# A change to a kernel

A Trainium2 kernel in raw Bass. Each change is traced through the code before it is run; then its result is given, and at the end why.

## The inputs

From the reference program:

~~~python
kernel_name = 'mk_gnn_ffn_d1_gnn_r8_d37eb0'
~~~

The reference program's inputs, by name, type and shape:

~~~text
x: float32 [6250, 256]
src: int32 [100000]
dst: int32 [100000]
L0_gnn_W1: float32 [512, 256]
L0_gnn_g1: float32 [512]
L0_gnn_b1: float32 [512]
L0_gnn_W2: float32 [256, 512]
L0_gnn_g2: float32 [256]
L0_gnn_b2: float32 [256]
L0_ffn_W1: float32 [256, 1024]
L0_ffn_b1: float32 [1024]
L0_ffn_Wg: float32 [1024, 8]
L0_ffn_bg: float32 [8]
L0_ffn_Wd: float32 [8, 1024, 256]
L0_ffn_bd: float32 [8, 256]
~~~

## The kernel

This version passes the check below. Parts that the changes do not touch are left out, as marked.

~~~python
from contextlib import ExitStack
import concourse.bass as bass
from concourse import mybir
F32, F16, I32, F32R = mybir.dt.float32, mybir.dt.float16, mybir.dt.int32, mybir.dt.float32r
I16, U8 = mybir.dt.int16, mybir.dt.uint8
ACT = mybir.ActivationFunctionType
ALU = mybir.AluOpType
AX = mybir.AxisListType
P = 128
N, C, IC, HID, NEXP, NE = 6250, 256, 512, 1024, 8, 100000
EPS = 1e-5
NT = -(-N // P)
NP_ = NT * P
LAST = N - (NT - 1) * P
KC, KI, KH = C // P, IC // P, HID // P
WIN = 5
# ... lines 17 to 22 left out
NADJ = max(DENSE)
NG = NT - DENSE[0]
NBUILT = NT - NADJ
HALF = 64
WJ = -(-HALF // WIN)
WP = NADJ * P // HALF
# ... lines 29 to 56 left out
NABS = KH * NEXP // 2
NITEM = NABS + XITEMS + W1ITEMS + WDITEMS
RAWR, PARTR = 4, 3
def gnn_ffn_kernel(nc, x, src, dst, w1t, g1, b1, w2t, g2, b2, fw1, fb1, fwg, fbg, fwd, fbd, out, upto=99):
    with ExitStack() as ctx:
        m = Names()
        m.sem = lambda name: ctx.enter_context(nc.semaphore(name))
# ... lines 64 to 80 left out
        m.at = at
        m.r1, m.r2, m.r3, m.r4, m.r5 = R1, R2, R3, R4, R5
# ... lines 83 to 94 left out
        m.ring_at = m.ff_at + 36864
        assert m.ring_at + 24576 <= R5 + 2 * WJ * WP * 4
        m.rows = at("rows", m.rows_at, [P, NT, RW], F32)
        m.w1 = at("fw1_parts", m.ff_at, [P, W1ITEMS, 2, 512], F16)
        m.end = END
        take = Place(m, R5)
# ... lines 101 to 105 left out
        m.id32 = small("id32", [P], F32)
# ... lines 107 to 143 left out
        m.ps = ctx.enter_context(nc.psum_tensor("ps", [P, 8, 512], F32))
        m.src_pad = nc.dram_tensor("src_pad", [EPAD], I32, kind="Internal").ap()
        m.dst_pad = nc.dram_tensor("dst_pad", [EPAD], I32, kind="Internal").ap()
        m.packed = nc.dram_tensor("packed", [EPAD], I32, kind="Internal").ap()
        m.edge_rows = nc.dram_tensor("edge_rows", [NROWS, P], I32, kind="Internal").ap()
        m.xn_dram = nc.dram_tensor("xn_dram", [NP_, 2 * C], F16, kind="Internal").ap()
        m.w1_dram = nc.dram_tensor("w1_dram", [W1ITEMS, P, 2 * 512], F16, kind="Internal").ap()
        m.wd_dram = nc.dram_tensor("wd_dram", [WDITEMS, P, 2 * 512], F16, kind="Internal").ap()
# ... lines 152 to 162 left out
        lead = prepare(nc, m, args)
# ... lines 164 to 179 left out
        self.m, self.next = m, start
# ... lines 181 to 196 left out
        last = dve.scalar_tensor_tensor(y, t, 1.5, y, ALU.add, ALU.mult)
# ... lines 198 to 202 left out
def prepare(nc, m, a):
    HP = EROWS
    NH = EW // P
# ... lines 206 to 212 left out
    at = lambda name, off, shape, dt: m.at(name, off, shape, dt)
# ... lines 214 to 218 left out
    take = Place(m, m.r3 + 37632)
# ... lines 220 to 224 left out
    take = Place(m, m.work)
    nodes, nodes16 = take("nodes", [P, NT], F32), take("nodes16", [P, NT], F32)
    rowf, rowi = take("nrowf", [P, NT], F32), take("nrowi", [P, NT], I32)
    cnt, first = take("cnt", [P, NT], F32), take("first", [P, NT + 1], F32)
    tri, ones16, hist = take("tri", [P, P], F16), take("ones16", [P, P], F16), take("hist", [P, NT], F16)
    step, lastrow = take("step", [P, P], F32), take("lastrow", [1, P], F32)
# ... lines 231 to 243 left out
    S = m.short_sem
    s_pad, s_dst, s_src, s_low, s_words, s_packed, s_rows, s_kept = (S("a_" + n) for n in ("pad", "dst", "src", "low", "words", "packed", "rows", "kept"))
# ... lines 246 to 260 left out
    def sync(sp):
        for pad, src, sem in ((dst_i, a.dst, s_dst), (src_i, a.src, s_src)):
            sp.dma_start(pad[0:FULL, :], src[0:FULL * EW].rearrange("(p n) -> p n", n=EW)).then_inc(sem, 16)
        sp.wait_ge(s_pad, 2)
        for pad, src, sem in ((dst_i, a.dst, s_dst), (src_i, a.src, s_src)):
            sp.dma_start(pad[FULL:FULL + 1, :], src[FULL * EW:(FULL + 1) * EW].rearrange("(p n) -> p n", n=EW)).then_inc(sem, 16)
            sp.dma_start(pad[FULL + 1:FULL + 2, 0:NE - (FULL + 1) * EW],
                         src[(FULL + 1) * EW:NE].rearrange("(p n) -> p n", p=1)).then_inc(sem, 16)
        sp.wait_ge(s_words, 2)
        sp.dma_start(m.packed.rearrange("(p n) -> p n", n=EW), words[:, :]).then_inc(s_packed, 16)
        sp.wait_ge(s_packed, 16)
        sp.wait_ge(s_xa, 16 * 3)
        sp.wait_ge(s_xb, 16 * 4)
        sp.dma_start(m.edge_rows, bass.AP(m.packed.tensor, 0, [[ROW, NROWS], [1, P]])).then_inc(s_rows, 16)
        sp.dma_start(m.dst_pad.rearrange("(p n) -> p n", n=EW), dst_i[:, :]).then_inc(s_kept, 16)
        sp.dma_start(m.src_pad.rearrange("(p n) -> p n", n=EW), src_i[:, :]).then_inc(s_kept, 16)
        scales[0](nc, sp)
        with nc.allow_non_contiguous_dma("batch norm's parameters to partitions"):
            for to, par in ((m.bn_g1, a.g1), (m.bn_b1, a.b1), (m.bn_g2, a.g2), (m.bn_b2, a.b2)):
                sp.dma_start(to[:, :], par.rearrange("(f p) -> p f", p=P)).then_inc(s_par, 16)
        for t0, t1 in STORES:
            sp.wait_ge(s_lo, t1)
            store_table(sp, m, m.table1, t0, t1, s_out)
        sp.wait_ge(s_par, 64)
        sp.wait_ge(s_kept, 32)
    def scalar(act):
        act.wait_ge(s_dst, 48)
        act.wait_ge(s_src, 48)
        for i in range(6):
            if i == 2:
                act.wait_ge(s_packed, 16)
            act.dma_start(m.x[:, 8 * i:8 * i + 8, :], a.x[1024 * i:1024 * (i + 1), :].rearrange("(t p) c -> p t c", p=P)
                          ).then_inc(s_xa if i < 3 else s_xb, 16)
        act.wait_ge(s_xtail, 1)
        act.dma_start(m.x[:LAST, NT - 1, :], a.x[(NT - 1) * P:N, :]).then_inc(s_xb, 16)
        act.wait_ge(s_shift, 1)
        for i in range(NT):
            act.activation(m.x[:, i, :], m.x[:, i, :], ACT.Identity, bias=shift[:, i:i + 1], scale=m.rstd[:, i:i + 1]).then_inc(s_xn, 1)
        act.wait_ge(s_edges, 16 * WJ)
        act.activation(lowf[:, :, :], bytes_of(edges[:, :, :])[:, :, :, 0], ACT.Copy).then_inc(s_lowf, 1)
        for b in range(NB):
            n = min(8, 2 * WJ - 8 * b)
            act.wait_ge(s_keyt, b + 1)
            act.activation(flat[:, 8 * b:8 * b + n, :], m.ps[:, KBANK[b], 0:n * WP].rearrange("e (k p) -> e k p", p=WP), ACT.Copy).then_inc(s_keys, 1)
        for n in range(BEFORE):
            keep_built(act, m, n)
        act.wait_ge(s_bs, 1)
        act.activation(m.bstart[:, :], m.ps[:, 6, 0:NT + 1], ACT.Copy).then_inc(s_bs, 1)
        act.wait_ge(s_xn, NT)
        act.wait_ge(s_kept, 32)
        act.wait_ge(scales[4], 1)
        act.wait_ge(s_scale, 1)
        for i in range(NT):
            act.activation(m.table1[:, i, :C], m.x[:, i, :], ACT.Copy, scale=scale[:, i:i + 1]).then_inc(s_hi, 1)
        act.wait_ge(s_lT, 1)
        act.activation(m.gloc[:, :, :].rearrange("p g j -> p (g j)"), m.ps[:, 5, 0:NL], ACT.Copy).then_inc(s_gl, 1)
        for n in range(BEFORE, GPB):
            keep_built(act, m, n)
# ... lines 319 to 427 left out
    def vector(dve):
# ... lines 429 to 444 left out
        wide = lambda k, n: head_f[:, k, :].unsqueeze(2).to_broadcast([HP, NH, n])
# ... lines 446 to 481 left out
        for s in range(2):
            half = slice(HALF * s, HALF * (s + 1))
# ... lines 484 to 543 left out
    lead = Names()
    lead.sync, lead.scalar, lead.gpsimd, lead.tensor, lead.vector = sync, scalar, gpsimd, tensor, vector
    lead.s_lo = s_lo
# ... lines 547 to 564 left out
    order, at, extra = [], [], list(range(NBUILT, NG))
# ... lines 566 to 580 left out
def window(w):
    half, j = divmod(w, WJ)
    return half, j, min(WIN, HALF - WIN * j)
def aggregate_tensors(m):
    a = Names()
    take = Place(m, m.work)
# ... lines 587 to 589 left out
    take = Place(m, x_at)
# ... lines 591 to 595 left out
    a.at, a.at_i, a.blk_i = take("x_at", [P, 1], F32), take("x_at_i", [1, 1], I32), take("x_blk_i", [1, 1], I32)
    a.cnt, a.cnt_i, a.end = take("x_cnt", [P, NT], F32), take("x_cnt_i", [P, NT], I32), take("x_end", [P, 2, NT], F32)
    a.first, a.sel, a.pick = take("x_first", [P, NT], F32), take("x_sel", [P, NT], F32), take("x_pick", [P, NT], F32)
    a.tmp = m.tmp_d
    a.raw, a.parts, a.xshift = take("cv_raw", [P, RAWR, 512], F32), m.at("cv_parts", m.r5, [P, PARTR, 1024], F16), a.pick
# ... lines 601 to 605 left out
    S = m.sem
# ... lines 607 to 617 left out
def convert(m, a, args):
    parts = lambda n: a.parts[:, (n - NABS) % PARTR, :]
# ... lines 620 to 629 left out
    def load(sp, n):
# ... lines 631 to 636 left out
        if what == "abs":
            k, q = divmod(i, NEXP // 2)
            from_, to = args.fwd[2 * q:2 * q + 2, k * P:(k + 1) * P, :].rearrange("e p c -> p e c"), raw(n).rearrange("p (e c) -> p e c", c=C)
        elif what == "x":
            if i < XITEMS - 1:
                from_, to = args.x[2 * i * P:2 * (i + 1) * P, :].rearrange("(t p) c -> p t c", p=P), raw(n).rearrange("p (t c) -> p t c", c=C)
            else:
                sp.wait_ge(a.s_zero, 2)
                from_, to = args.x[(NT - 1) * P:N, :], raw(n)[:LAST, 0:C]
        elif what == "w1":
            k, half = divmod(i, 2)
            from_, to = args.fw1[k * P:(k + 1) * P, half * 512:(half + 1) * 512], raw(n)
        else:
            e, k = divmod(i, KH // 2)
            from_, to = args.fwd[e, 2 * k * P:2 * (k + 1) * P, :].rearrange("(t p) c -> p t c", p=P), raw(n).rearrange("p (t c) -> p t c", c=C)
        sp.dma_start(to, from_).then_inc(a.s_raw[n % RAWR], 16)
    def store(sp, n):
# ... lines 654 to 657 left out
        if what == "x":
            k = min(2, NT - 2 * i)
            to = m.xn_dram[2 * i * P:(2 * i + k) * P, :].rearrange("(t p) c -> p t c", p=P)
            from_ = parts(n)[:, 0:512 * k].rearrange("p (t c) -> p t c", c=512)
        else:
            to, from_ = (m.w1_dram if what == "w1" else m.wd_dram)[i, :, :], parts(n)
# ... lines 664 to 718 left out
    def first(dve):
        dve.scalar_tensor_tensor(a.xshift[:, :], m.mean[:, :], -1.0, m.rstd[:, :], ALU.mult, ALU.mult).then_inc(a.s_zero, 1)
    return load, store, high, low, first
def one_hots(dve, m, n):
# ... lines 723 to 726 left out
    for i in range(2):
        half, j, _ = window(2 * g + i)
        w = 2 * (k - NBUILT) + half
        dve.tensor_scalar(a.oh_r[:, n % OHR, i, :], m.iota_r[:, :], m.keyrem[:, 1, j, w:w + 1], None, ALU.is_equal)
        last = dve.tensor_scalar(a.oh_k[:, n % OHR, i, :], m.iota_k[:, :], m.keyrem[:, 0, j, w:w + 1], None, ALU.is_equal)
# ... lines 732 to 737 left out
    at = 0
    for i in range(2):
        keys = window(2 * g + i)[2] * NT
        last = pe.matmul(m.ps[:, n % 3, at:at + keys], a.oh_r[:, n % OHR, i, :], a.oh_k[:, n % OHR, i, 0:keys],
                         start=True, stop=True)
        at += keys
    last.then_inc(a.s_build, 1)
def keep_built(act, m, n):
# ... lines 746 to 750 left out
    half, j, first = window(2 * g)
    d0, wide = half * HALF + WIN * j, first + window(2 * g + 1)[2]
# ... lines 753 to 759 left out
def aggregate(nc, m, args, second, table, agg, dis, lead=None):
# ... lines 761 to 779 left out
    def again(eng, before, each, after=None):
# ... lines 781 to 847 left out
    def v_again(dve):
        def before():
# ... lines 850 to 867 left out
            for k in range(6):
                of, to, by = a.end[:, k % 2, :], a.end[:, 1 - k % 2, :], 1 << k
# ... lines 870 to 875 left out
        def each(it):
# ... lines 877 to 975 left out
    def t_again(pe):
        def each(it):
# ... lines 978 to 1034 left out
    def p_again(pool):
        def each(it):
# ... lines 1037 to 1067 left out
    def s_again(sp):
        def each(it):
            sp.wait_ge(a.x_at, it + 1)
            sp.sem_inc(a.x_seen, 1)
            at = sp.value_load(a.at_i[0:1, 0:1], min_val=0, max_val=NE)
            for to, pad in ((a.src, m.src_pad), (a.dst, m.dst_pad)):
                sp.dma_start(to[:, :], pad[bass.ds(at, XT * P)].rearrange("(p j) -> p j", j=XT)).then_inc(a.x_idx, 16)
# ... lines 1075 to 1111 left out
def linear(nc, m, a):
    take = Place(m, m.work)
# ... lines 1114 to 1120 left out
    take = Place(m, m.r4)
# ... lines 1122 to 1125 left out
    S = m.middle_sem
# ... lines 1127 to 1155 left out
    with nc.Block() as block:
# ... lines 1157 to 1167 left out
        def _(pool):
# ... lines 1169 to 1172 left out
            pool.tensor_tensor(w2_lo[:, :, :], raw2[:, :, :], w2_hi[:, :, :].bitcast(F32), ALU.subtract).then_inc(s_w2lo, 1)
            for sem in m.early:
                pool.sem_clear(sem)
# ... lines 1176 to 1178 left out
            def step(i, q, k, n):
                if n is None or n >= HR:
                    pool.wait_ge(s_r, k + 2)
                    pool.wait_ge(s_mm2, i + (1 + 2 - HR))
                else:
                    pool.wait_ge(s_r, n // 2 + 1)
                pool.tensor_copy(four(h_hi, q), h_all[:, :, :, bass.ds(i * P, P)]).then_inc(s_hhi, 1)
            walk2(pool, step)
        @block.vector
        def _(dve):
# ... lines 1189 to 1191 left out
            def w_low(q):
                f0, f1 = HALVES[q]
                dve.wait_ge(s_whi, q + 1)
                dve.tensor_tensor(w_lo[:, :, f0:f1], raw[:, :, f0:f1], w_hi[:, :, f0:f1].bitcast(F32), ALU.subtract).then_inc(s_wlo, 1)
            def low(s, par):
                dve.wait_ge(s_uhi, s + 1)
                dve.tensor_tensor(u_lo[:, par, :, :], m.agg1[:, :, cols1(s)], u_hi[:, par, :, :].bitcast(F32),
                                  ALU.subtract).then_inc(s_ulo, 1)
# ... lines 1200 to 1226 left out
            dve.tensor_tensor(m.aff_b1[:, :], m.bn_b1[:, :], tmp[:, :], ALU.subtract).then_inc(s_aff, 1)
# ... lines 1228 to 1233 left out
            dve.sem_inc(s_tlo, 4)
            def split(i, q, n):
# ... lines 1236 to 1238 left out
                dve.tensor_tensor(four(h_lo, q), h_all[:, :, :, bass.ds(i * P, P)], four(h_hi, q).bitcast(F32), ALU.subtract).then_inc(s_split, 1)
            def table_low(i, bank):
                dve.wait_ge(s_thi, i + 1)
                dve.scalar_tensor_tensor(m.table2[:, bass.ds(i, 1), C:].rearrange("p a c -> p (a c)"), m.ps[:, bank, 0:C],
                                         m.dis2[:, bass.ds(i, 1)], m.table2[:, bass.ds(i, 1), :C].rearrange("p a c -> p (a c)"),
                                         ALU.mult, ALU.subtract).then_inc(s_tlo, 1)
# ... lines 1245 to 1253 left out
        def _(act):
            act.sem_inc(s_h, 4)
            act.wait_ge(s_raw, 16)
            def w_high(q):
                f0, f1 = HALVES[q]
                act.activation(w_hi[:, :, f0:f1], raw[:, :, f0:f1], ACT.Copy).then_inc(s_whi, 1)
            def high(s, par):
                act.wait_ge(s_mm, 2 * s + 2)
                act.activation(u_hi[:, par, :, :], m.agg1[:, :, cols1(s)], ACT.Copy).then_inc(s_uhi, 1)
            def evacuate(s, par):
                for q in range(2):
                    act.wait_ge(s_mm, 2 * s + (q + 1 + 4))
                    act.activation(h_of[q][:, :, cols1(s)], m.ps[:, 4 * par + 2 * q:4 * par + 2 * q + 2, 0:SB], ACT.Copy).then_inc(s_h, 1)
# ... lines 1267 to 1284 left out
            def table_high(i, bank):
                act.wait_ge(s_mm2, i + (1 + 2))
                act.activation(m.table2[:, bass.ds(i, 1), :C].rearrange("p a c -> p (a c)"), m.ps[:, bank, 0:C], ACT.Copy,
                               scale=m.dis2[:, bass.ds(i, 1)]).then_inc(s_thi, 1)
# ... lines 1289 to 1301 left out
        def _(pe):
            pe.sem_inc(s_mm, 4)
# ... lines 1304 to 1325 left out
            pe.sem_inc(s_mm2, 2)
# ... lines 1327 to 1336 left out
def finish_gnn(nc, m, a):
# ... lines 1338 to 1340 left out
    xnr = m.at("xn_ring", m.ring_at + RT * C * 4, [P, RT, 2 * C], F16)
    take = Place(m, m.work)
# ... lines 1343 to 1347 left out
    S = m.sem
    s_ve, s_mh, s_rs, s_aff, s_v, s_sum = (S("g_" + n) for n in ("ve", "mh", "rs", "aff", "v", "sum"))
    s_h, s_x1, s_ve3, s_rs3, s_shift3, s_wg = (S("g_" + n) for n in ("h", "x1", "ve3", "rs3", "shift3", "wg"))
    s_in = [S(f"g_in{q}") for q in range(RG)]
    pairs = [(2 * g, min(2, NT - 2 * g)) for g in range(-(-NT // 2))]
    groups = [(GT * q, min(GT, NT - GT * q)) for q in range(-(-NT // GT))]
    done = [-(-(t0 + k) // 2) for t0, k in groups]
# ... lines 1355 to 1361 stand in the diff
            if t0 + k < NT:
                sp.dma_start(xr[:, at:at + k, :], a.x[t0 * P:(t0 + k) * P, :].rearrange("(t p) c -> p t c", p=P)).then_inc(s_in[q % RG], 16)
            else:
                sp.dma_start(xr[:LAST, at, :], a.x[t0 * P:N, :]).then_inc(s_in[q % RG], 16)
            sp.dma_start(xnr[:, at:at + k, :], m.xn_dram[t0 * P:(t0 + k) * P, :].rearrange("(t p) c -> p t c", p=P)).then_inc(s_in[q % RG], 16)
        for q in range(RG):
            load(q)
# ... lines 1369 to 1374 stand in the diff
        sp.dma_start(m.w1[:, :, :, :].rearrange("p n h c -> p n (h c)"), m.w1_dram.rearrange("n p f -> p n f")).then_inc(gw.s_w1, 16)
        sp.wait_ge(s_h, len(pairs))
    def gpsimd(pool, beside):
        pool.memset(mh[:, :], -0.5).then_inc(s_mh, 1)
        pool.wait_ge(s_mh, 1)
        pool.wait_ge(s_ve, 1)
        pool.tensor_tensor(rs2[:, :], ve2[:, :], mh[:, :KC], ALU.pow).then_inc(s_rs, 1)
        for q, (t0, k) in enumerate(groups):
            t = slice(t0, t0 + k)
            pool.wait_ge(s_ve3, q + 1)
            pool.tensor_tensor(rs3[:, t], ve3[:, t], mh[:, t], ALU.pow).then_inc(s_rs3, 1)
            if q in beside:
                beside[q]()
    def vector(dve, beside):
# ... lines 1389 to 1397 left out
        dve.tensor_tensor(b2[:, :], m.bn_b2[:, :], tmp[:, :], ALU.subtract).then_inc(s_aff, 1)
# ... lines 1399 to 1406 left out
        def stats(g):
# ... lines 1408 to 1410 left out
            for i in range(t0, t0 + k):
                dve.bn_stats(st3[:, i, :], m.rows[:, i, 0:C]).then_inc(s_sum, 1)
            if t0 + k == sum(groups[q]):
                first, n = groups[q]
                t = slice(first, first + n)
                dve.wait_ge(s_sum, first + n)
# ... lines 1417 to 1420 left out
        def logit_weights():
# ... lines 1422 to 1424 left out
            dve.tensor_tensor(gw.wg[:, :, NEXP:], gw.wg_raw[:, :, :], gw.wg[:, :, 0:NEXP], ALU.subtract).then_inc(s_wg, 1)
        def shifts(q):
            first, n = groups[q]
# ... lines 1428 to 1445 left out
    def scalar(act, beside):
        def affine(q):
            t0, k = groups[q]
            for h in range(KC):
                v = m.agg2[:, h, t0 * P:(t0 + k) * P]
                last = act.activation(v, v, ACT.Identity, bias=b2[:, h:h + 1], scale=a2[:, h:h + 1])
            last.then_inc(s_v, 1)
        def normalise(q):
            t0, k = groups[q]
            act.wait_ge(s_shift3, q + 1)
            for i in range(t0, t0 + k):
                act.activation(m.rows[:, i, 0:C], m.rows[:, i, 0:C], ACT.Identity, bias=shift3[:, i:i + 1], scale=rs3[:, i:i + 1]).then_inc(m.s_normed, 1)
        act.wait_ge(s_aff, 1)
        AHEAD = 4
        for q in range(AHEAD):
            affine(q)
        for q in range(len(groups)):
            normalise(q)
            if q in beside:
                beside[q]()
            if q + AHEAD < len(groups):
                affine(q + AHEAD)
    def tensor(pe, beside):
        for g, (t0, k) in enumerate(pairs):
            q = t0 // GT
            if t0 % GT == 0:
                pe.wait_ge(s_in[q % RG], 32 * (q // RG + 1))
            if g >= 4:
                pe.wait_ge(s_x1, g - 3)
            pe.wait_ge(s_v, q + 1)
            for i in range(k):
                acc = m.ps[:, g % 4, i * C:(i + 1) * C]
                for n in range(2):
                    pe.matmul(acc, m.id16[:, :], xnr[:, (t0 + i) % RT, n * C:(n + 1) * C], start=n == 0, stop=False)
                for h in range(KC):
                    last = pe.matmul(acc[:, h * P:(h + 1) * P], m.agg2[:, h, (t0 + i) * P:(t0 + i + 1) * P], m.id32[:, :],
                                     start=False, stop=h == KC - 1)
            last.then_inc(s_h, 1)
            if g in beside:
                beside[g]()
        pe.wait_ge(s_wg, 1)
        pe.wait_ge(gw.s_w1, 16)
        pe.wait_ge(s_x1, len(pairs))
    lead = Names()
    lead.sync, lead.gpsimd, lead.vector, lead.scalar, lead.tensor = sync, gpsimd, vector, scalar, tensor
    return lead
def ffn_bounds(m, a):
    raw = m.at("w1f_abs", m.r1 + 20480, [P, KC, HID], F32)
    take = Place(m, m.r1 + 28672)
    wg_abs, babs = take("wg_abs", [P, KH, NEXP], F32), take("babs", [P, KH], F32)
    S = m.short_sem
# ... lines 1497 to 1521 left out
def ffn_powers(m):
    s_low, s_lowT, s_one, s_G = (m.sem("h_" + n) for n in ("low", "lowT", "one", "G"))
    m.s_powers = m.sem("h_powers")
    asum, rb, prod, low, one, inv = m.pw_asum, m.pw_rb, m.pw_prod, m.pw_low, m.pw_one, m.pw_inv
    def turn(pe):
        pe.wait_ge(s_low, 1)
        pe.transpose(m.ps[:1, 0, 0:P], low[:, :], m.id32[:, :])
        pe.transpose(m.ps[:1, 0, P:2 * P], m.hsum[:, :], m.id32[:, :]).then_inc(s_lowT, 1)
# ... lines 1530 to 1532 left out
    def on_vector(dve, stage):
# ... lines 1534 to 1540 left out
        if stage == 0:
# ... lines 1542 to 1547 left out
            dve.tensor_reduce(low[:, :], prod[:, :], AX.X, ALU.min).then_inc(s_low, 1)
# ... lines 1549 to 1552 left out
        else:
# ... lines 1554 to 1561 left out
            dve.sem_inc(m.s_powers, 1)
# ... lines 1563 to 1567 left out
UB = 4
QT, HFR = 4, 4
# ... lines 1570 to 1572 left out
def hidden_semaphores(m, tag):
    u = Names()
    u.first = 0
    u.tr = m.sem(f"{tag}_tr")
    u.xthi = m.sem(f"{tag}_xthi")
    u.xt = m.sem(f"{tag}_xt")
    u.up = m.sem(f"{tag}_up")
    u.gelu = m.sem(f"{tag}_gelu")
    u.hi = m.sem(f"{tag}_hi")
    u.own = m.sem(f"{tag}_own")
    u.split = m.sem(f"{tag}_split")
    u.done = m.sem(f"{tag}_done")
    return u
def pe_ahead(pe, u):
    pe.sem_inc(u.up, 2 * KH)
    pe.sem_inc(u.done, 2)
def dve_ahead(dve, u):
    dve.sem_inc(u.xt, 1)
    dve.sem_inc(u.split, KH)
def pe_transpose(pe, m, u, i, rows, ntile):
    pe.wait_ge(u.xt, i + (u.first + 1))
# ... lines 1594 to 1596 left out
    last.then_inc(u.tr, 1)
def pe_hidden(pe, m, u, i, par, ntile, between):
    n = ntile * P
    i = i + u.first
    pe.wait_ge(u.xt, i + 2)
    for h in range(KH):
        pe.wait_ge(u.gelu, i * KH + (h + 1))
        half, at = divmod(h * P, 512)
# ... lines 1605 to 1608 left out
        last.then_inc(u.up, 1)
        if h in between:
            between[h]()
def act_xt(act, m, u, i, par, ntile):
    i = i + u.first
    act.wait_ge(u.tr, i + 1)
    act.wait_ge(u.up, i * KH + KH)
    act.activation(m.xt_hi[:, par, :, 0:ntile * P],
                   m.ps[:, TBANK, :].rearrange("p (k n) -> p k n", k=KC)[:, :, 0:ntile * P], ACT.Copy).then_inc(u.xthi, 1)
def act_hidden(act, m, u, i, par, ntile, nxt):
    n = ntile * P
    i = i + u.first
    def high(h):
        if h in DVE_HIGH:
            return
        act.wait_ge(u.gelu, i * KH + (h + 1 + UB))
        act.activation(m.h_hi[:, par, h, 0:n], m.hf[:, h, 0:n], ACT.Copy, scale=m.beta[:, h:h + 1]).then_inc(u.hi, 1)
    for h in range(KH):
        act.wait_ge(u.up, i * KH + (h + 1 + 2 * KH))
# ... lines 1628 to 1637 left out
def dve_xt(dve, m, u, i, par, ntile):
    i = i + u.first
    dve.wait_ge(u.xthi, i + 1)
    dve.tensor_tensor(m.xt_lo[:, par, :, 0:ntile * P],
                      m.ps[:, TBANK, :].rearrange("p (k n) -> p k n", k=KC)[:, :, 0:ntile * P],
                      m.xt_hi[:, par, :, 0:ntile * P], ALU.subtract).then_inc(u.xt, 1)
def dve_hidden(dve, m, u, i, par, ntile, nxt, between={}):
# ... lines 1645 to 1647 left out
    for h in range(KH):
        if h in DVE_HIGH:
            dve.wait_ge(u.gelu, i * KH + (h + 1 + UB))
# ... lines 1651 to 1655 left out
        dve.scalar_tensor_tensor(m.h_lo[:, par, h, 0:n], m.hf[:, h, 0:n], m.beta[:, h:h + 1], m.h_hi[:, par, h, 0:n],
                                 ALU.mult, ALU.subtract).then_inc(u.split, 1)
# ... lines 1658 to 1662 left out
MAXT = 56
assert MAXT * P >= N + NEXP * (P - 1) - P + 1 and REG >= NP_ + P
RW = C + 3
def gate_weights(m):
    g = Names()
    take = Place(m, m.work + 6144)
    g.wg_raw, g.wg = take("wg_raw", [P, KH, NEXP], F32), take("wg", [P, KH, 2 * NEXP], F16)
    g.bg = take("bgB", [P, NEXP], F32)
    g.next = take.next
    g.s_w1, g.s_par = m.sem("i_w1"), m.sem("i_par")
    return g
def gate(nc, m, a, lead):
    rows = m.rows
    wg, bg = m.gw.wg, m.gw.bg
    take = Place(m, m.gw.next)
    tri, ones16 = take("tri", [P, P], F16), take("ones16", [P, P], F16)
    prio, run = take("prio", [P, NEXP], F32), take("run", [P, NEXP], F32)
    lg, mx = take("lg", [P, NT, NEXP], F32), take("mx", [P, QT], F32)
    now = take("now", [P, QT, NEXP], F32)
    sc, best = take("sc", [P, QT, NEXP], F32), take("best", [P, QT], F32)
    oh, ohf = take("oh", [P, 2, QT, NEXP], F16), take("ohf", [P, 2, QT, NEXP], F32)
    rk, slotf, slot = take("rk", [P, QT, NEXP], F32), take("slotf", [P, QT], F32), take("slot", [P, NT], I32)
# ... lines 1685 to 1700 stand in the diff
    (s_const, s_oh, s_rk, s_slot, s_scat,
     s_init, s_choose, s_place, s_lgfree, s_pads, s_stage, s_ex, s_prob, s_store) = (S("i_" + n) for n in (
         "const", "oh", "rk", "slot", "scat",
         "init", "choose", "place", "lgfree", "pads", "stage", "ex", "prob", "store"))
# ... lines 1705 to 1736 stand in the diff
            for e in range(NEXP):
                at = sp.value_load(padi[0:1, e:e + 1], min_val=e * REG, max_val=e * REG + NP_)
                sp.dma_start(m.sorted_rows[bass.ds(at, P), :], prow[:, :]).then_inc(s_padded, 16)
            sp.wait_ge(s_probS, 1)
# ... lines 1741 to 1743 left out
        def _(pool):
            pool.iota(rows[:, :, C].bitcast(I32), [[P, NT]], base=0, channel_multiplier=1).then_inc(s_const, 1)
# ... lines 1746 to 1752 left out
                               base=LAST - 1, pattern=[[0, 1]], channel_multiplier=-1).then_inc(s_const, 1)
            pool.iota(prow[:, C:C + 1].bitcast(I32), [[0, 1]], base=N, channel_multiplier=0).then_inc(s_const, 1)
            pool.iota(prio[:, :], [[-1, NEXP]], base=NEXP, channel_multiplier=0, allow_small_or_imprecise_dtypes=True).then_inc(s_const, 1)
            for t in (run, m.reg_base):
# ... lines 1757 to 1771 stand in the diff
                pool.wait_ge(u.done, i + 1)
                pool.tensor_scalar(h_hi[:, i % 2, h, 0:wide], hf[:, h % HFR, 0:wide], m.beta[:, h:h + 1], None, ALU.mult).then_inc(u.own, 1)
            def scatter(p):
                if not 0 <= p < NPAIR:
                    return
                pool.wait_ge(s_slot, p // 2 + 1)
                for t in range(2 * p, 2 * p + pair_tiles(p)):
# ... lines 1779 to 1793 stand in the diff
        @block.tensor
# ... lines 1795 to 1822 stand in the diff
                    pe.wait_ge(s_lgfree, i + 1)
                for j in range(ntile):
                    for n, h in enumerate((h_hi, h_lo)):
                        for k in range(KH):
# ... lines 1827 to 1829 left out
            def ranks(i, par, ntile, n):
                pe.wait_ge(s_oh, i + 1)
                if n is None or n > 2:
                    pe.wait_ge(s_slot, i)
                for j in range(ntile):
                    pe.matmul(m.ps[:, RB, j * NEXP:(j + 1) * NEXP], tri[:, :], oh[:, par, j, :], start=True, stop=j == 0)
                    for b in range(j):
                        pe.matmul(m.ps[:, RB, j * NEXP:(j + 1) * NEXP], ones16[:, :], oh[:, par, b, :], start=False, stop=b == j - 1)
# ... lines 1838 to 1854 stand in the diff
            for i in range(NQ - 2, NQ):
                ranks(i, i % 2, tiles(i), i)
            pe.wait_ge(s_prob, 1)
            pe.transpose(m.ps[:NT, 3, 0:P], m.probs[:, :], m.id32[:, :]).then_inc(s_probT, 1)
# ... lines 1859 to 1870 stand in the diff
                        return
                    act.wait_ge(u.gelu, i * KH + (h + 1 + UB))
                    act.activation(h_hi[:, par, h, 0:wide], hf[:, h % HFR, 0:wide], ACT.Copy, scale=m.beta[:, h:h + 1]).then_inc(u.hi, 1)
                for h in range(KH):
                    act.wait_ge(u.up, i * KH + (h + 1 + 2 * KH))
                    act.wait_ge(u.split, i * KH + (h + 1))
                    act.activation(hf[:, h % HFR, 0:wide], m.ps[:, h % UB, 0:wide], ACT.Gelu, bias=m.b1f[:, h:h + 1],
                                   scale=m.unscale[:, 0:1]).then_inc(u.gelu, 1)
                    if h == 0:
# ... lines 1880 to 1908 stand in the diff
                    ins.then_inc(s_choose, 1)
                    dve.wait_ge(s_choose, i * 7 + n)
                dve.wait_ge(u.done, i + 3)
                ps = m.ps[:, bank, 0:16 * ntile].rearrange("p (t e) -> p t e", e=16)
                l = now[:, t, :]
                lk(dve.scalar_tensor_tensor(l, ps[:, :, 0:NEXP], m.inv_g[:, 0:1], bg[:, :].unsqueeze(1).to_broadcast([P, ntile, NEXP]), ALU.mult, ALU.add), 1)
                lk(dve.scalar_tensor_tensor(l, ps[:, :, NEXP:], m.inv_g[:, 0:1], l, ALU.mult, ALU.add), 2)
                lk(dve.tensor_reduce(mx[:, t], l, AX.X, ALU.max), 3)
                lk(dve.tensor_tensor(l, l, mx[:, t].unsqueeze(2).to_broadcast([P, ntile, NEXP]), ALU.subtract), 4)
                dve.sem_inc(s_lgfree, 1)
                dve.tensor_copy(lg[:, bass.ds(QT * i, ntile), :], l)
                lk(dve.scalar_tensor_tensor(sc[:, t, :], l, 0.0, prio[:, :].unsqueeze(1).to_broadcast([P, ntile, NEXP]), ALU.is_equal, ALU.mult), 5)
                lk(dve.tensor_reduce(best[:, t], sc[:, t, :], AX.X, ALU.max), 6)
                lk(dve.tensor_tensor(ohf[:, par, t, :], sc[:, t, :], best[:, t].unsqueeze(2).to_broadcast([P, ntile, NEXP]), ALU.is_equal), 7)
# ... lines 1923 to 1925 left out
            def place(dve, i, par, ntile):
                t = slice(0, ntile)
# ... lines 1928 to 1931 left out
                lk(dve.tensor_tensor(rk[:, t, :], m.ps[:, RB, 0:NEXP * ntile].rearrange("p (t e) -> p t e", e=NEXP),
                                     run[:, :].unsqueeze(1).to_broadcast([P, ntile, NEXP]), ALU.add), 1)
                lk(dve.tensor_tensor(rk[:, t, :], rk[:, t, :], ohf[:, par, t, :], ALU.mult), 2)
# ... lines 1935 to 1941 stand in the diff
                    if h in POOL_HIGH:
                        dve.wait_ge(u.own, i * len(POOL_HIGH) + (POOL_HIGH.index(h) + 1))
                    else:
                        highs += 1
# ... lines 1946 to 1962 stand in the diff
                choose(dve, i, i % 2, tiles(i), LB if i < NQ - 1 else LASTB)
                place(dve, i - 1, (i - 1) % 2, tiles(i - 1))
            place(dve, NQ - 1, (NQ - 1) % 2, tiles(NQ - 1))
            dve.tensor_copy(padi[:, :], run[0:1, :]).then_inc(s_pads, 1)
            link(dve.tensor_tensor(nt[:, :], run[0:1, :], m.reg_base[0:1, :], ALU.subtract))
# ... lines 1968 to 1972 left out
            for to, by in ((tb, 1), (tb2, 2), (tb, 4)):
                link(dve.tensor_copy(to[:, 0:by], of[:, 0:by]))
                link(dve.tensor_tensor(to[:, by:NEXP], of[:, by:NEXP], of[:, 0:NEXP - by], ALU.add))
# ... lines 1976 to 1993 left out
def experts(nc, m, a):
    RB4 = 4
    take = Place(m, m.rows_at)
# ... lines 1997 to 2001 left out
    take = Place(m, m.ff_at + 8192)
    m.xt_hi, m.xt_lo = take("xt_hi", [P, 2, KC, 2 * P], F16), take("xt_lo", [P, 2, KC, 2 * P], F16)
# ... lines 2004 to 2008 left out
    S = m.sem
# ... lines 2010 to 2014 left out
    NPAIR = MAXT // 2
    DB = 5
    with nc.Block() as block:
        @block.sync
        def _(sp):
            def load(i, q):
                for j in range(2):
                    at = sp.value_load(m.tile_row[0:1, bass.ds(2 * i + j, 1)], min_val=0, max_val=NEXP * REG)
                    sp.dma_start(r[:, q, j, :], m.sorted_rows[bass.ds(at, P), :]).then_inc(s_row[q], 16)
            for i in range(RB4):
                load(i, i)
                if i == 0:
                    sp.dma_start(bd[:, :, :].rearrange("p e c -> p (e c)"), bass.AP(a.fbd.tensor, 0, [[0, P], [1, NEXP * C]])).then_inc(s_bd, 16)
# ... lines 2028 to 2032 left out
        def _(pool):
            pool.wait_ge(m.s_prob, 16)
            for i in range(NPAIR + 1):
                par, q = i % 2, i % RB4
                if i >= 2:
                    pool.wait_ge(s_st[par], 32 * (i // 2))
                    pool.sem_inc(s_used, 1)
# ... lines 2040 to 2049 left out
            for par in range(2):
                pool.wait_ge(s_st[par], 32 * (NPAIR // 2))
        @block.tensor
        def _(pe):
            pe_ahead(pe, u)
            def transpose(i, par, q, uses):
                pe.wait_ge(s_row[q], uses)
                pe_transpose(pe, m, u, i, lambda j, k: r[:, q, j, k * P:(k + 1) * P], 2)
            def down(pe, i, par):
                for j in range(2):
                    e = pe.value_load(m.tile_exp[0:1, bass.ds(2 * i + j, 1)], min_val=0, max_val=NEXP - 1)
                    if j == 0:
                        pe.wait_ge(u.split, KH * i + KH * (u.first + 2))
# ... lines 2063 to 2070 left out
            def step(i, q, k):
                par = q % 2
                pe_hidden(pe, m, u, i, par, 2, {1: lambda: transpose(i + 1, 1 - par, (q + 1) % RB4, k * 32 + 32 * (1 + (q + 1) // RB4))})
                down(pe, i - 1, 1 - par)
# ... lines 2075 to 2087 left out
        def _(act):
# ... lines 2089 to 2095 left out
            act.sem_inc(u.gelu, UB)
# ... lines 2097 to 2107 left out
        def _(dve):
            dve_ahead(dve, u)
            dve.sem_inc(s_y, 2)
            dve.sem_inc(s_out, 2)
            def results(i, par, k):
                e = [dve.value_load(m.tile_exp[0:1, bass.ds(2 * i + j, 1)], min_val=0, max_val=NEXP - 1) for j in range(2)]
                dve.wait_ge(u.done, i + (u.first + 3))
                dve.wait_ge(s_gx[par], k * 32 + 32)
                dve.wait_ge(s_xt1, i + 1)
                for j in range(2):
                    dve.scalar_tensor_tensor(y[:, par, j, :], m.ps[:, DB + j, 0:C], m.inv_g[:, 0:1],
                                             bd[:, bass.ds(e[j], 1), :].rearrange("p a c -> p (a c)"), ALU.mult, ALU.add).then_inc(s_y, 1)
# ... lines 2120 to 2155 left out
~~~

## The check

Each version is built for the chip and then run in the instruction-level simulator with its race detector on. The run must end, and the outputs must be finite and agree with the reference within bounds. A version can fail by a data race, a semaphore race, a deadlock, NaN or inf, wrong values, a read of memory that it has not written, or a refusal by the build. The simulator fills memory that was never written with NaN and refuses most reads of bytes that still belong to an earlier tile. The race detector takes semaphore waits and drains, with what follows from them, as order. Queue order serves between TensorE's matmuls and transposes, except in the row-tile case below; on another engine it does not order a compute instruction's write after an earlier compute instruction's read, whatever the distance. It also counts as data races, when nothing orders them, two engines on one PSUM bank and 32-partition quadrant, reads included; two matmuls from different row tiles of one tiling mode into one bank and quadrant; and two Pool instructions in which different Q7 cores both read or both write the same 16 partitions, the cores being counted from each operand's start partition. A wait on an engine's compute instruction covers its earlier compute instructions. Most reads of SBUF or PSUM bytes last written under another tensor's name are refused, padding included.

## Change 1, to the kernel above

~~~diff
--- before.py
+++ after.py
@@ -1355,7 +1355,7 @@
     gw = m.gw
     m.s_normed = S("g_normed")
     assert take.next <= m.work + 6144
-    def sync(sp):
+    def sync(sp, beside):
         def load(q):
             t0, k = groups[q]
             at = t0 % RT
@@ -1369,6 +1369,8 @@
         for q in range(len(groups) - RG):
             sp.wait_ge(s_x1, done[q])
             load(q + RG)
+            if q in beside:
+                beside[q]()
             if q == 3:
                 sp.dma_start(gw.wg_raw[:, :, :], a.fwg.rearrange("(k p) e -> p k e", p=P)).then_inc(gw.s_par, 16)
                 sp.dma_start(gw.bg[:, :], bass.AP(a.fbg.tensor, 0, [[0, P], [1, NEXP]])).then_inc(gw.s_par, 16)
@@ -1685,16 +1687,17 @@
     valid = take("valid", [P, 1], F32)
     padi, prow = take("padi", [1, NEXP], I32), take("prow", [P, RW], F32)
     probT = take("probT", [NT, P], F32)
-    stage = take("stage", [P, 2, 2, C], F32)
     tv, tb, nt, nti = take("tv", [1, 64], F32), take("tb", [1, NEXP], F32), take("nt", [1, NEXP], F32), take("nti", [1, NEXP], I32)
     te, tr_, tf = take("te", [1, 64], F32), take("tr_", [1, 64], F32), take("tf", [1, 64], F32)
     tb2 = take("tb2", [1, NEXP], F32)
     m.probs = take("probs", [P, NT], F32)
     take = Place(m, m.ff_at + 8192)
-    xt_hi, xt_lo = take("q_xt_hi", [P, 2, KC, QT * P], F16), take("q_xt_lo", [P, 2, KC, QT * P], F16)
+    xt = take("q_xt", [P, 2, 2, 2, KC, 2 * P], F16)
     hf = take("q_hf", [P, HFR, QT * P], F32)
     h_hi, h_lo = take("q_h16_hi", [P, 2, KH, QT * P], F16), take("q_h16_lo", [P, 2, KH, QT * P], F16)
-    assert take.next <= m.ring_at + 24576
+    parts = take("q_parts", [P, QT, 2, KC, 2, P], F16)
+    assert take.next <= m.r5 + 2 * WJ * WP * 4
+    s_cast, s_low, s_xt = m.sem("i_cast"), m.sem("i_low"), [m.sem("i_xt0"), m.sem("i_xt1")]
     tq, tw = (hf[0:1, q, :].rearrange("a (e t) -> a e t", t=64) for q in range(2))
     u = hidden_semaphores(m, "quad")
     S = m.sem
@@ -1705,32 +1708,48 @@
     s_probT, s_probS, s_padded = S("i_probT"), S("i_probS"), S("i_padded")
     m.s_prob, m.s_wd = s_store, S("i_wd")
     NPAIR, NQ = -(-NT // 2), -(-NT // QT)
-    TB, LB, LASTB, RB = (4, 7), 5, 4, 6
+    LB, LASTB, RB = 5, 4, 6
     tiles = lambda i: min(QT, NT - QT * i)
     pair_tiles = lambda p: min(2, NT - 2 * p)
     assert NT % QT == 1 and NQ % 2 == 1
     def steps(eng, step):
         for i in range(4):
-            step(eng, i, i % 2, i)
+            step(eng, i, i % 2, i, None)
         with eng.Fori(2, NQ // 2 - 1) as k:
-            step(eng, 2 * k, 0, None)
-            step(eng, 2 * k + 1, 1, None)
+            step(eng, 2 * k, 0, None, k)
+            step(eng, 2 * k + 1, 1, None, k)
         for i in range(NQ - 3, NQ):
-            step(eng, i, i % 2, i)
+            step(eng, i, i % 2, i, None)
     def to_come(n):
         if n is None:
             return 2
         return -(-tiles(n + 1) // 2) if n + 1 < NQ else 0
-    def transposed(par, half, ntile):
-        return (slice(None), par, slice(None), slice(half * 2 * P, half * 2 * P + ntile * P))
+    def rows_by(t, n):
+        return rows[:, t:t + n, 0:C].rearrange("p t (k c) -> p k t c", c=P)
     with nc.Block() as block:
         @block.sync
         def _(sp):
-            lead.sync(sp)
-            for e in range(0, NEXP, 2):
+            def turn(p):
+                n, par = pair_tiles(p), p // 2 % 2
+                sp.wait_ge(s_low, p + 1)
+                if p >= 4:
+                    sp.wait_ge(u.up, (p // 2 + 1) * KH)
+                if n == 2:
+                    to, from_ = xt[:, par, p % 2, :, :, :].rearrange("c h k n -> c (h k n)"), parts[:, p % 4, :, :, :, :]
+                    sp.dma_start_transpose(to.rearrange("c (b n) -> c b n", n=P), from_.rearrange("p h k j c -> p (h k j c)")).then_inc(s_xt[par], 16)
+                else:
+                    for h in range(2):
+                        for k in range(KC):
+                            sp.dma_start_transpose(xt[:, par, p % 2, h, k, 0:P].unsqueeze(1), parts[:, p % 4, h, k, 0, :]).then_inc(s_xt[par], 16)
+            def load_wd(e):
                 n = KH // 2
                 sp.dma_start(m.wd[:, e:e + 2, :, :, :, :].rearrange("p e k h t c -> p (e k) (h t c)"),
                              m.wd_dram[e * n:(e + 2) * n, :, :].rearrange("n p f -> p n f")).then_inc(m.s_wd, 16)
+            lead.sync(sp, {8: lambda: (turn(0), turn(1))})
+            for p in range(2, NPAIR):
+                turn(p)
+                if 4 <= p < 8:
+                    load_wd(2 * (p - 4))
             sp.wait_ge(s_const, 8)
             sp.dma_start(m.sorted_rows[NEXP * REG:NEXP * REG + P, :], prow[:, :]).then_inc(s_padded, 16)
             sp.wait_ge(s_pads, 1)
@@ -1757,15 +1776,15 @@
                 pool.iota(t[:, :], [[REG, NEXP]], base=0, channel_multiplier=0, allow_small_or_imprecise_dtypes=True).then_inc(s_const, 1)
             pool.iota(tv[:, :], [[1, 64]], base=0, channel_multiplier=0, allow_small_or_imprecise_dtypes=True).then_inc(s_const, 1)
             pool.wait_ge(s_const, 8)
-            def copy(p):
+            def cast(p):
                 if p >= NPAIR:
                     return
                 n = pair_tiles(p)
-                if p >= 2:
-                    pool.wait_ge(u.tr, p - 1)
+                if p >= 4:
+                    pool.wait_ge(s_xt[p // 2 % 2], 32 * (p // 4))
                 else:
-                    pool.wait_ge(m.s_normed, 2 * p + 2)
-                pool.tensor_copy(stage[:, p % 2, 0:n, :], rows[:, 2 * p:2 * p + n, 0:C]).then_inc(s_stage, 1)
+                    pool.wait_ge(m.s_normed, 2 * p + n)
+                pool.tensor_copy(parts[:, p % 4, 0, :, 0:n, :], rows_by(2 * p, n)).then_inc(s_cast, 1)
             def high(i, h):
                 wide = tiles(i) * P
                 pool.wait_ge(u.gelu, i * KH + (h + 1 + UB))
@@ -1779,15 +1798,15 @@
                     n = P if t < NT - 1 else LAST
                     pool.indirect_dma_start(m.sorted_rows, bass.IndirectOffsetOnAxis(ap=slot[:n, t:t + 1], axis=0),
                                             rows[:n, t, :], None).then_inc(s_scat, 16)
-            lead.gpsimd(pool, {4: lambda: copy(0), 5: lambda: copy(1)})
+            lead.gpsimd(pool, {4: lambda: cast(0), 5: lambda: cast(1)})
             pool.wait_ge(m.s_normed, NT)
             for p in (2, 3):
-                copy(p)
+                cast(p)
             for i in range(NQ):
                 for half in range(2):
                     high(i, POOL_HIGH[half])
                     scatter(2 * (i - 3) + half)
-                    copy(2 * i + (4 + half))
+                    cast(2 * i + (4 + half))
             for p in range(2 * (NQ - 3), NPAIR):
                 scatter(p)
             pool.wait_ge(s_scat, 16 * NT)
@@ -1795,28 +1814,22 @@
         def _(pe):
             pe.sem_inc(u.up, 2 * KH)
             pe.sem_inc(u.done, 2)
-            def transpose(p, par, ntile):
-                pe.wait_ge(s_stage, p + 1)
-                pe.wait_ge(u.xt, p + 1)
-                for j in range(ntile):
-                    for k in range(KC):
-                        last = pe.transpose(m.ps[:, TB[par], k * 2 * P + j * P:k * 2 * P + (j + 1) * P],
-                                            stage[:, par, j, k * P:(k + 1) * P], m.id32[:, :])
-                last.then_inc(u.tr, 1)
-            def hidden(i, par, n, between):
-                wide = (QT if n is None else tiles(n)) * P
+            def hidden(i, par, n, k):
+                halves, each = (2, 2 * P) if n is None or tiles(n) == QT else (1, P)
+                wide = halves * each
                 for h in range(KH):
                     if h == 0:
-                        pe.wait_ge(u.xt, i * 2 + (4 if n is None else 2 + -(-tiles(n) // 2)))
+                        if n is None:
+                            pe.wait_ge(s_xt[par], k * 32 + 32)
+                        else:
+                            pe.wait_ge(s_xt[par], 32 * (n // 2) + (32 if tiles(n) == QT else 16 * 2 * KC))
                     pe.wait_ge(u.gelu, i * KH + (h + 1))
                     half, at = divmod(h * P, 512)
-                    for q, (w, x) in enumerate(((0, xt_hi), (1, xt_hi), (0, xt_lo))):
-                        for k in range(KC):
-                            last = pe.matmul(m.ps[:, h % UB, 0:wide], m.w1[:, 2 * k + half, w, at:at + P], x[:, par, k, 0:wide],
-                                             start=q == 0 and k == 0, stop=q == 2 and k == KC - 1)
+                    for q, (w, x) in enumerate(((0, 0), (1, 0), (0, 1))):
+                        for c in range(KC):
+                            last = pe.matmul(m.ps[:, h % UB, 0:wide].rearrange("p (a n) -> p a n", a=halves), m.w1[:, 2 * c + half, w, at:at + P],
+                                             xt[:, par, 0:halves, x, c, 0:each], start=q == 0 and c == 0, stop=q == 2 and c == KC - 1)
                     last.then_inc(u.up, 1)
-                    if h in between:
-                        between[h]()
             def logits(i, par, ntile, bank=LB):
                 pe.wait_ge(u.split, i * KH + (KH + HFR))
                 if bank == LB:
@@ -1838,17 +1851,13 @@
                 for j in range(ntile):
                     last = pe.matmul(m.ps[:, RB, QT * NEXP:(QT + 1) * NEXP], ones16[:, :], oh[:, par, j, :], start=j == 0, stop=j == ntile - 1)
                 last.then_inc(s_rk, 1)
-            def step(pe, i, par, n):
-                between = {}
-                for half in range(to_come(n)):
-                    ntile = 2 if n is None else min(2, tiles(n + 1) - 2 * half)
-                    between[1 + 3 * half] = lambda half=half, ntile=ntile: transpose(2 * i + (2 + half), half, ntile)
-                hidden(i, par, n, between)
+            def step(pe, i, par, n, k):
+                hidden(i, par, n, k)
                 if n is None or n >= 2:
                     ranks(i - 2, par, QT, n)
                 if n is None or n >= 1:
                     logits(i - 1, 1 - par, QT)
-            lead.tensor(pe, {16: lambda: transpose(0, 0, 2), 18: lambda: transpose(1, 1, 2)})
+            lead.tensor(pe, {})
             pe.wait_ge(s_const, 8)
             steps(pe, step)
             logits(NQ - 1, (NQ - 1) % 2, tiles(NQ - 1), LASTB)
@@ -1859,12 +1868,7 @@
         @block.scalar
         def _(act):
             act.sem_inc(u.gelu, UB)
-            def xt_high(p, i, par, half, ntile):
-                act.wait_ge(u.tr, p + 1)
-                act.wait_ge(u.up, i * KH + KH)
-                act.activation(xt_hi[transposed(par, half, ntile)],
-                               m.ps[:, TB[half], :].rearrange("p (k n) -> p k n", k=KC)[:, :, 0:ntile * P], ACT.Copy).then_inc(u.xthi, 1)
-            def step(act, i, par, n):
+            def step(act, i, par, n, k):
                 wide = (QT if n is None else tiles(n)) * P
                 def high(h):
                     if h in POOL_HIGH:
@@ -1880,29 +1884,21 @@
                         act.wait_ge(u.done, i + 1)
                     else:
                         high(h - 1)
-                    if h in (2, 5) and (h - 2) // 3 < to_come(n):
-                        half = (h - 2) // 3
-                        xt_high(2 * i + (2 + half), i + 1, 1 - par, half, 2 if n is None else min(2, tiles(n + 1) - 2 * half))
                 high(KH - 1)
-            def first():
-                for half in range(2):
-                    xt_high(half, 0, 0, half, 2)
-            lead.scalar(act, {6: first})
+            lead.scalar(act, {})
             steps(act, step)
             act.wait_ge(s_oh, NQ)
             act.activation(lg[:, :, :], lg[:, :, :], ACT.Exp).then_inc(s_ex, 1)
         @block.vector
         def _(dve):
             link = chain_on(m, dve)
-            dve.sem_inc(u.xt, 2)
             dve.sem_inc(u.split, HFR)
             dve.sem_inc(s_lgfree, 1)
             link(dve.memset(ones16[:, :], 1.0))
-            def xt_low(p, par, half, ntile):
-                dve.wait_ge(u.xthi, p + 1)
-                dve.tensor_tensor(xt_lo[transposed(par, half, ntile)],
-                                  m.ps[:, TB[half], :].rearrange("p (k n) -> p k n", k=KC)[:, :, 0:ntile * P],
-                                  xt_hi[transposed(par, half, ntile)], ALU.subtract).then_inc(u.xt, 1)
+            def x_low(p, q, t, ntile):
+                dve.wait_ge(s_cast, p + 1)
+                dve.tensor_tensor(parts[:, q, 1, :, 0:ntile, :], rows[:, bass.ds(t, ntile), 0:C].rearrange("p t (k c) -> p k t c", c=P),
+                                  parts[:, q, 0, :, 0:ntile, :], ALU.subtract).then_inc(s_low, 1)
             def choose(dve, i, par, ntile, bank=LB):
                 t = slice(0, ntile)
                 def lk(ins, n):
@@ -1935,7 +1931,7 @@
                 lk(dve.tensor_tensor(run[:, :], run[:, :], m.ps[:, RB, QT * NEXP:(QT + 1) * NEXP], ALU.add), 3)
                 lk(dve.tensor_reduce(slotf[:, t], rk[:, t, :], AX.X, ALU.add), 4)
                 dve.tensor_copy(slot[:, bass.ds(QT * i, ntile)], slotf[:, t]).then_inc(s_slot, 1)
-            def step(dve, i, par, n):
+            def step(dve, i, par, n, k):
                 wide = (QT if n is None else tiles(n)) * P
                 highs = 0
                 for h in range(KH):
@@ -1946,17 +1942,16 @@
                         dve.wait_ge(u.hi, i * (KH - len(POOL_HIGH)) + highs)
                     dve.scalar_tensor_tensor(h_lo[:, par, h, 0:wide], hf[:, h % HFR, 0:wide], m.beta[:, h:h + 1], h_hi[:, par, h, 0:wide],
                                              ALU.mult, ALU.subtract).then_inc(u.split, 1)
-                    if h in (2, 5) and (h - 2) // 3 < to_come(n):
-                        half = (h - 2) // 3
-                        xt_low(2 * i + (2 + half), 1 - par, half, 2 if n is None else min(2, tiles(n + 1) - 2 * half))
-                    if h == 0 and (n is None or n >= 3):
+                    if h < to_come(n):
+                        x_low(2 * i + (2 + h), 2 * (1 - par) + h, QT * i + (QT + 2 * h), 2 if n is None else min(2, tiles(n + 1) - 2 * h))
+                    if h == 2 and (n is None or n >= 3):
                         place(dve, i - 3, 1 - par, QT)
-                    if h == 1 and (n is None or n >= 2):
+                    if h == 3 and (n is None or n >= 2):
                         choose(dve, i - 2, par, QT)
             def first():
                 for half in range(2):
-                    xt_low(half, 0, half, 2)
-            lead.vector(dve, {22: first})
+                    x_low(half, half, 2 * half, 2)
+            lead.vector(dve, {16: first})
             dve.wait_ge(s_const, 8)
             steps(dve, step)
             for i in range(NQ - 2, NQ):
~~~

### Trace

1. The diff, hunk by hunk.
- Lead `sync` takes `beside` and calls it after `load(q + RG)`.
- `stage`, `q_xt_hi` and `q_xt_lo` go. `q_xt` [P,2,2,2,KC,256] F16 and `q_parts` [P,4,2,KC,2,128] F16 come, the latter placed last. The space assert moves from `m.ring_at + 24576` to `m.r5 + 2 * WJ * WP * 4`. New semaphores are `s_cast`, `s_low`, `s_xt[0..1]`.
- Banks `TB` (4, 7) are dropped, and `steps` passes `k`.
- SP gains `turn` (DMA transposes), and the `wd` loads are interleaved.
- Pool: `copy` becomes `cast` into `parts[.., 0, ..]`.
- PE: transposes go, and `hidden` reads `xt` under `s_xt`.
- ACT: `xt_high` goes. DVE: `xt_low` becomes `x_low`, `first` moves from 22 to 16, and `place`/`choose` move to h 2 and 3.

2. Constants. NT = 49, LAST = 106, NQ = 13, NPAIR = 25, KC = 2, KH = 8. `steps` runs quads 0-3, then k = 2, 3, 4 (quads 4-9), then 10-12.

3. Does the transpose layout match? The source is `parts[:, p % 4]` flattened as (h k j c), 1024 wide, so block b = 4h + 2k + j. The destination (h k n) with n = 256 splits into blocks of 128 with the same b. Each block is 128×128, so element [c, b, node] is correct. The source and destination are 2-byte and SBUF, 128 partitions, at offsets that are multiples of 32 B, issued from SP. That satisfies the Trainium skill's "DMA Transpose" constraints. `hidden` reads `xt[:, par, 0:2, x, c, 0:256]` in the order (pair, j, node), which is the tile order. It is 512 columns, one bank. Closed.

4. Do the `s_xt` counts hold? Quad i gives 2 × 16 on parity i % 2. Quad 0 waits for 32; quad 4 (k=2) waits for 96, and quads 0, 2, 4 give 96. Quad 12 has one tile: 4 transposes give 64, and the wait is 32·6 + 64 = 256 with 192 before it. Matches. Two DMAs share a semaphore in flight, but each wait asks for the full total of everything issued. The next quad of that parity cannot be issued early: `turn(p)` for quad i waits `u.up >= (i+1)*8`, with 16 pre-added, so quads 0..i-2 are finished in `hidden`. Closed.

5. Is reuse of `parts` slots ordered? `cast(4)` waits `s_xt[0] >= 32`, both transposes of quad 0. `cast(8)` waits 64, and `cast(24)` waits 192. `x_low(p)` waits `s_cast >= p+1`, hence follows that wait. `x_low` runs for pairs 2i+2 and 2i+3 with q = 2(1-par)+h: i = 0 gives pairs 2, 3 in slots 2, 3; i = 1 gives pairs 4, 5 in slots 0, 1. Right. Among themselves these accesses close.

6. Where does `parts` lie? From `m.ff_at + 8192`: `q_xt` is 2·2·2·2·256·2 = 8192 B, to ff+16384. `q_hf` is 4·512·4 = 8192, to ff+24576. `h_hi` and `h_lo` are 2·8·512·2 = 16384 each, to ff+57344. `q_parts` is 4·2·2·2·128·2 = 8192, covering ff+57344 to ff+65536. The old total ended at ff+57344, below the old bound of ff+61440.

7. What else lives there during the lead? `m.ring_at = m.ff_at + 36864`, and 24576 B are reserved: ff+36864 to ff+61440. `xn_ring` starts at `m.ring_at + RT * C * 4` and holds RT·1024 B, so with the matching F32 x ring it takes RT·2048 B. The definition of RT is left out. The reservation of 24576 is exactly RT = 12. For GT, `if t0 % GT == 0` inside a pair loop, a last group of a single tile (the `xr[:LAST, at, :]` branch) and `beside` keys up to 8 all fit GT = 4, giving 13 groups and RG = 3. Then `xn_ring` is ff+49152 to ff+61440, with slot s at ff+49152+1024s. `parts` slots 0 and 1 (2048 B each) occupy ff+57344 to ff+61440, which is `xn_ring` slots 8-11.

8. Is the ring dead when `parts` is first written? The old `h_hi`/`h_lo` also overlap the ring, but their writes come after each engine's lead; the old `xt` buffers, written inside the lead, lay at ff+8192 to ff+16384, clear of it. The new `cast(0)` and `cast(1)` run inside `lead.gpsimd` at q = 4 and 5, and `x_low(0)`, `x_low(1)` inside `lead.vector` at 16. `cast(0)` waits only `s_ve3 >= 5` and `m.s_normed >= 2`. Neither speaks of the ring beyond the early pairs.

9. By hand. Group 5 is tiles 20-23, slots 20 % 12 = 8 to 11; group 8 is tiles 32-35 and group 11 tiles 44-47, in the same slots. PE reads `xnr[:, 8, ...]` for pair 10, again for pair 16 and pair 22. `cast(0)` writes `parts[:, 0, 0]`, 1024 B, exactly slot 8. Statistics of group 4 need pairs 8 and 9, so `s_ve3 >= 5` gives Pool order after pair 9 at least. SP's `load(8)` comes at q = 5 behind `s_x1 >= done[5]` = 12, with no wait on `s_cast`. Pool waits on no `s_in` and SP, before `load(8)`, waits on nothing of Pool's cast. So the DMA write of `xnr` slot 8 and Pool's write of the same bytes have no order. PE's later pairs read those bytes with only `s_in`, `s_x1` and `s_v`, none of which orders them with the cast.

10. Does anything later order it? At q = 8 SP waits `s_x1 >= 18`, runs `load(11)` into slots 8-11, and only then `turn(0)`. DVE's `x_low` stands at pair 16, so on this path `load(11)` overwrites the cast data, and `turn(0)` would read bytes last written as `xn_ring`. That is a second fault, a refused read, but it comes later than the unordered writes around group 8.

11. Would a smaller ring close it? With RT = 8 the ring ends at ff+53248 and `parts` is clear. The printed size 24576 speaks for 12, but the line is left out, so some doubt remains.

12. Remaining places. The lead has no cycle visible: `turn(0)` needs `x_low(0)` at DVE 16, which needs `cast(0)`, which needs group 4's statistics and `normalise(0)`; all precede `s_x1 >= 18`. The exact lag of statistics in DVE's lead is left out. `place(i-3)` then `choose(i-2)` keep their order. Pool's `cast` reads F32 and writes F16 in SBUF on its own partitions. Only SP is seen transposing, so the two-stream corruption the Trainium skill warns of does not appear in the printed lines.

13. Weighing. First met is the overlap of `parts` slots 0-1 with `xn_ring` slots 8-11 while the ring is live: Pool's `cast(0)` against SP's loads and PE's reads. The refused read in `turn(0)` follows later; wrong sums would follow too. The forecast is a data race, provided RT is 12.

Verdict before the run: it fails with a data race (chance of passing: 21 in 100).

### Result

The version failed with a data race.

~~~text
RaceCondition: Single-core race (core 0)
WRITE(xn_ring_16803) without proper synchronization with prior op WRITE(q_parts_16849) which is Pool instruction #848, but this WRITE is only synchronized with Pool instructions through #846. The current op is SDMA packets on HWDGE queue of SP (qSPDynamicHW) engines 0,1,2,3,4,5,6,7,8,9,10,11,12,13,14,15 (#267 on engine 0).
Prior Instruction I-17119 :  PL TensorCopy wait:S[g_normed]>=2 out=[dt.float16@q_parts_16849_set:[[4096, 128], [1, 512]]] in=[dt.float32@rows_59_set:[[12691, 128], [128, 2], [259, 2], [1, 128]]]  update:S[i_cast]++1
Current Instruction I-16878 :  SP DMACopy out=[dt.float16@xn_ring_16803_set+4096:[[6144, 128], [512, 4], [1, 512]]] in=[dt.float16@xn_dram_set+2097152:[[512, 128], [65536, 4], [1, 512]]] queue=qSPDynamicHW mode=Copy oob_is_err=True cce_op=AluOpType.bypass single_packet=False ant_dge_precooked=True  update:S[g_in2]+=16
~~~

## Trying a fix

Steps 7 and 9 found it: pitch 6144 over 512 gives `RT` = 12; offset 4096 is slot 8, and source offset 2097152 is tile 32, `load(8)`. Pool #848 is `cast(0)`. `q_parts` must lie below `m.ring_at`; waits alone would not save data from `load(11)`.

~~~diff
--- before.py
+++ after.py
@@ -1694,7 +1694,7 @@
     take = Place(m, m.ff_at + 8192)
     xt = take("q_xt", [P, 2, 2, 2, KC, 2 * P], F16)
+    parts = take("q_parts", [P, QT, 2, KC, 2, P], F16)
     hf = take("q_hf", [P, HFR, QT * P], F32)
     h_hi, h_lo = take("q_h16_hi", [P, 2, KH, QT * P], F16), take("q_h16_lo", [P, 2, KH, QT * P], F16)
-    parts = take("q_parts", [P, QT, 2, KC, 2, P], F16)
     assert take.next <= m.r5 + 2 * WJ * WP * 4
     s_cast, s_low, s_xt = m.sem("i_cast"), m.sem("i_low"), [m.sem("i_xt0"), m.sem("i_xt1")]
~~~

`q_parts` now covers ff+16384 to ff+24576, below the ring at ff+36864, and the total stays ff+65536. `q_hf` ends at ff+32768; `h_hi` and `h_lo` cross the rings, but their writes follow PE's wait for all of `s_x1`. Left-out tensors in the gap, the later `place` against Pool's `scatter`, and the lag of the lead's statistics could hide a second fault. A pass is the likelier outcome. Chance of passing: 75 in 100.

The patched version passed the check.

The pass confirms that `q_parts` at ff+16384 to ff+24576 closes the race, and none of the second faults that the forecast feared showed. The place below `m.ring_at` is one choice, not a must: bytes clear of the rings and of every other tensor live then would serve as well. This cures the fault: the bytes are now disjoint, no wait is added, and the early casts and DMA transposes stay in the lead. It gives up nothing of the change. That no left-out tensor holds the gap in the lead rests on this run; the patched version was not run on a chip.

## Why change 1 failed

The deciding rule comes from the code and the check: two tensors may share bytes only if each write of one is ordered against the uses of the other, and no value that is still to be read is overwritten. Before the change, the buffers written inside the lead lay clear of the rings, and `h_hi` and `h_lo`, which overlap them, were first written in `steps`, after the lead.

A chip would be harmed (not run): `load(8)` or `load(11)` can replace the cast rows before `turn(0)`, and the cast can replace ring rows before TensorE reads them.

The trace in hindsight. The forecast was right, by the reported cause. Step 9 decided it, resting on the byte sums of steps 6 and 7. Step 7 inferred RT = 12, GT = 4 and RG = 3 from left-out definitions. The message bears out the first by its row pitch and fits the other two by its four tiles from tile 32 and by `g_in2`. That settles the doubt of step 11. Step 9 says too much in one detail: for pair 22 TensorE waits `s_x1 >= 19`, and if VectorE's left-out loop calls `first` at pair 16, as step 10 takes it, that wait follows `x_low(0)` and so `cast(0)`. For pair 16 the waits of step 9 give no such order.

The second fault of step 10 follows from the same overlap; no run shows it, and the patched version does not have it. The left-out lines of the lead in step 12 stay unseen, but the pass shows no deadlock there.

To carry over. When a change adds a buffer that is first written in an earlier phase, as by `cast` inside the lead here, add up its byte range against every tensor still live in that phase. A relaxed space assert shows only that the buffer fits, not that its bytes are free.
